# A change to a kernel

A Trainium2 kernel in raw Bass. Each change is traced through the code before it is run; then its result is given, and at the end why.

## The inputs

From the reference program:

~~~python
kernel_name = 'mk_conv_attn_hybrid_d4_conv_nhwc256_r4_23a715'
~~~

The reference program's inputs, by name, type and shape:

~~~text
x: float32 [4, 16, 16, 64]
L0_conv_wq: float32 [64, 8]
L0_conv_bq: float32 [8]
L0_conv_wk: float32 [64, 8]
L0_conv_bk: float32 [8]
L0_conv_wv: float32 [64, 64]
L0_conv_bv: float32 [64]
L0_conv_wo: float32 [64, 64]
L0_conv_bo: float32 [64]
L1_conv_wq: float32 [64, 64]
L1_conv_bq: float32 [64]
L1_conv_wk: float32 [64, 64]
L1_conv_bk: float32 [64]
L1_conv_wv: float32 [64, 64]
L1_conv_bv: float32 [64]
L1_conv_rpb: float32 [8, 13, 13]
L2_ffn_Wr: float32 [64, 8]
L2_ffn_br: float32 [8]
L2_ffn_W1: float32 [8, 64, 128]
L2_ffn_b1: float32 [8, 128]
L2_ffn_W2: float32 [8, 128, 64]
L2_ffn_b2: float32 [8, 64]
L2_ffn_gamma: float32 [64]
L2_ffn_beta: float32 [64]
L3_attn_att_w: float32 [192]
L3_attn_z_w: float32 [64, 128]
L3_attn_z_b: float32 [64]
L3_attn_r_w: float32 [64, 128]
L3_attn_r_b: float32 [64]
L3_attn_f_w: float32 [64, 128]
L3_attn_f_b: float32 [64]
L3_ffn_gate_w: float32 [64, 8]
L3_ffn_gate_b: float32 [8]
L3_ffn_w1: float32 [8, 64, 256]
L3_ffn_b1: float32 [8, 256]
L3_ffn_w2: float32 [8, 256, 64]
L3_ffn_b2: float32 [8, 64]
~~~

## The kernel

This version passes the check below. Parts that the changes do not touch are left out, as marked.

~~~python
from contextlib import ExitStack
import numpy as np
import concourse.bass as bass
from concourse import mybir
P = 128
B, HW, C = 4, 16, 64
N = HW * HW
TB = N // P
T = B * TB
C1 = C + 1
D0 = C // 8
NH, HD, WIN = 8, 8, 7
# ... lines 13 to 16 left out
GROUP = 32
# ... lines 18 to 26 left out
E2, F2, TOPK = 8, 128, 2
CAP2 = float(-(-B * N * 5 // (4 * E2)))
# ... lines 29 to 36 left out
F32, F32R, BF16, I32, U32 = (mybir.dt.float32, mybir.dt.float32r, mybir.dt.bfloat16,
# ... lines 38 to 43 left out
def columns(*pairs):
    at, where = 0, {}
    for name, width in pairs:
        where[name] = slice(at, at + width)
        at += width
    return where, at
# ... lines 50 to 58 stand in the diff
            return ctx.enter_context(nc.sbuf_tensor(name, shape, dt))
        sems = {}
        def sem(name):
            if name not in sems:
                sems[name] = ctx.enter_context(nc.semaphore(name))
            return sems[name]
        bank = [ctx.enter_context(nc.psum_tensor(f"bank{i}", [P, 512], F32)) for i in range(8)]
# ... lines 66 to 70 left out
        onesb = sb("onesb", [P, P], BF16)
# ... lines 72 to 76 left out
        def view(mem, *shape):
            at = taken.get(id(mem), 0)
            size = int(np.prod(shape[1:]))
# ... lines 80 to 84 left out
        def view16(mem, *shape):
            at = taken.get(id(mem), 0)
            size = int(np.prod(shape[1:])) // 2
# ... lines 88 to 98 left out
        ident = Cs[:, CST["ident"]]
        X = sb("X", [P, T, C])
        VX = sb("VX", [P, T, C1])
        XT = sb("XT", [C1, B * N])
# ... lines 103 to 119 left out
        part = view16(half_mem, P, 3, B * N)
# ... lines 121 to 139 left out
        ln_nm = {s: sb("ln_nm" + s, [P, T]) for s in LN}
        ln_nb = {s: sb("ln_nb" + s, [P, T]) for s in LN}
        ON_ACT = [("b", 0), ("u", 1), ("c", 0), ("d", 0)]
        XN = {s: sb("XN" + s, [P, T, C1]) for s in "abc"}
        XF = {s: sb("XF" + s, [C1, B * N]) for s in "ab"}
# ... lines 145 to 151 stand in the diff
        rdenc = sb("rdenc", [P, T])
        X3 = sb("X3", [P, T, C])
        WAs = sb("WAs", [C1, WA_W])
        W2A = view(half_mem, P, E2, C)
        msum = sb("msum", [C, B])
        mean2 = sb("mean2", [C1, B])
        lg = sb("lg", [B, 8, E2])
# ... lines 159 to 165 left out
        W1sel = view(stack_mem, C1, B * TOPK, F2)
        W2sel = view(stack_mem, P, B * TOPK, C)
        chosen = sb("chosen", [P, B * TOPK])
        b2w = sb("b2w", [C, B * TOPK, E2])
# ... lines 170 to 213 left out
        y3 = view(mid_mem, P, T, C)
# ... lines 215 to 223 left out
        def normed(engine, s, b):
            half = b // (B // 2)
            if (s, half) in ON_ACT:
                engine.wait_ge(sem("xn_act"), B // 2 * ON_ACT.index((s, half)) + b % (B // 2) + 1)
            else:
                others = sum((s, h) in ON_ACT for h in range(half))
                engine.wait_ge(sem(s + "_xn"), b + 1 - B // 2 * others)
        X1T_BANK = (0, 5, 6, 7)
        NORM_GROUPS = ((0, 1), (1, 1), (2, 2))
        UP3 = ((bank[3], bank[4]), (bank[5], bank[2]))
        TURN_Y = (bank[6], bank[3], bank[4])
        block = ctx.enter_context(nc.Block())
        o_t = out.rearrange("b (q p) c -> b p q c", p=P)
        def store_parts(queue, b, parts, at):
            queue.wait_ge(sem("qk_mid" if parts == 2 else "qk_low"), b)
            queue.dma_start(qk_parts[b - 1, at:at + parts].rearrange("i r n -> r i n"),
                            part[:, 0:parts, b * N:b * N + N]).then_inc(sem(f"parts_stored{b}"), 16)
        def load_stack(queue, b):
            queue.wait_ge(sem(f"parts_stored{b}"), 2 * 16)
            for piece in range(3):
                for side, stack in ((0, QS), (1, KSt)):
                    first = side * piece
                    rows = qk_parts[b - 1, first:first + 3].rearrange("i (d s h) n -> s (i d) (h n)", d=HD, s=2)[side]
                    queue.dma_start(stack[3 * HD * piece:3 * HD * piece + 3 * HD, b - 1, :, :]
                                    .rearrange("r h n -> r (h n)"), rows).then_inc(sem(f"stack_landed{b}"), 16)
        def final(sp):
            for b in range(0, B, 2):
                sp.wait_ge(sem("y6"), b + 2)
                for k in range(2):
                    sp.dma_start(o_t[b + k], Y6[:, TB * (b + k):TB * (b + k) + TB, :]) \
                        .then_inc(sem("out_stored"), 16)
            sp.wait_ge(sem("out_stored"), 16 * B)
        @block.sync
        def _(sp):
            sp.dma_start(XT[:, :], xt).then_inc(sem("xt_landed"), 16)
            sp.dma_start(Cs[:, :], cst).then_inc(sem("cst_landed"), 16)
            sp.dma_start(X[:, :, :], x.rearrange("b (q p) c -> p (b q) c", p=P)).then_inc(sem("x_landed"), 16)
# ... lines 261 to 266 stand in the diff
                load_stack(sp, b)
            sp.wait_ge(sem("x2_done"), B)
            sp.dma_start(W2A[:, :, :], w2a).then_inc(sem("w2a_landed"), 16)
            sp.dma_start(gb[:, :, :], lnw.unsqueeze(0).to_broadcast([P, 2, C])).then_inc(sem("gb_landed"), 16)
            sp.dma_start(W3s[:, :, :], w3).then_inc(sem("w3_landed"), 16)
            sp.dma_start(W2B[:, :, :, :], w2b).then_inc(sem("w2b_landed"), 16)
            final(sp)
        @block.gpsimd
        def _(pool):
# ... lines 276 to 283 left out
            pool.tensor_copy(identb[:, :], ident).then_inc(sem("pool_const"), 1)
            for k, (tile, value) in enumerate([
                    (XN["a"][:, :, C:C1], 1.0), (XN["c"][:, :, C:C1], 1.0), (XF["a"][C:C1, :], 1.0),
                    (XF["b"][C:C1, :], 1.0),
# ... lines 288 to 294 left out
            def group_scale(group):
                first, count = NORM_GROUPS[group]
                c = slice(first, first + count)
# ... lines 298 to 302 left out
            def low_part(b):
                c = slice(b * N, b * N + N)
                pool.wait_ge(sem("qk_mid"), b)
                pool.tensor_tensor(part[:, 2, c], qkr[:, c], part[:, 1, c], ALU.subtract).then_inc(sem("qk_low"), 1)
            group_scale(0)
            group_scale(1)
            low_part(1)
            group_scale(2)
            for b in range(2, B):
                low_part(b)
            pool.wait_ge(sem("biasK_landed"), 16)
            pool.wait_ge(sem("pool_const"), 9)
            some_heads = slice(PE_HEADS[0], NH, PE_HEADS[1] - PE_HEADS[0])
            pool.tensor_copy(bias_part[:, 0, :, :], biasK[:, some_heads, :]).then_inc(sem("bias_part"), 1)
            pool.wait_ge(sem("bias_part"), 1)
            pool.tensor_tensor(bias_rest[:, :, :], biasK[:, some_heads, :], bias_part[:, 0, :, :], ALU.subtract) \
                .then_inc(sem("bias_part"), 1)
# ... lines 320 to 325 stand in the diff
                pool.wait_ge(sem("ln_ve"), n + 1)
                pool.tensor_tensor(ln_rs[s][:, t], ln_ve[s][:, t], mhalf[:, t], ALU.pow).then_inc(sem("ln_rs"), 1)
                if (s, half) in ON_ACT:
                    pool.wait_ge(sem("ln_rs"), n + 1)
                    pool.wait_ge(sem("ln_nm"), ON_ACT.index((s, half)) + 1)
                    pool.tensor_tensor(ln_nb[s][:, t], ln_nm[s][:, t], ln_rs[s][:, t], ALU.mult) \
# ... lines 332 to 340 left out
            pool.tensor_tensor(X3b[:, :, :], X3[:, :, :], gb[:, 1, :].unsqueeze(1).to_broadcast([P, T, C]), ALU.add) \
# ... lines 342 to 349 left out
            pool.tensor_tensor(SD[:, :, :], ident.unsqueeze(1).to_broadcast([P, T, P]),
                               sid[:, :].unsqueeze(2).to_broadcast([P, T, P]), ALU.mult).then_inc(sem("sd"), 1)
            for h in range(2):
                t = slice(h * T // 2, (h + 1) * T // 2)
                if h == 0:
                    pool.wait_ge(sem("y3"), 1)
                else:
                    pool.wait_ge(sem("y3_a"), T // 2)
                pool.tensor_tensor(Y6[:, t, :], y3[:, t, :], X5[:, t, :], ALU.add).then_inc(sem("sum3"), 1)
        @block.tensor
        def _(pe):
            def keep_warm(n, idle):
                for _ in range(n):
                    pe.matmul(idle[:, :].rearrange("p (k q) -> p k q", k=4), onesb[:, :],
                              onesb[:, :].unsqueeze(1).to_broadcast([P, 4, P]), start=True, stop=True)
            pe.wait_ge(sem("onesb"), 1)
# ... lines 366 to 378 left out
            def transpose_p(b):
                for k in range(TB):
                    for q in range(TB):
                        last = pe.transpose(bank[6 + b % 2][:, k * N + q * P:k * N + q * P + P],
                                            S_P[:, b, q, k * P:k * P + P], ident)
                return last
            def attend(b, values, width):
                for k in range(TB):
                    last = pe.matmul(bank[2 + b % 2][0:width, 0:N], values[:, TB * b + k, 0:width],
                                     S_PT[:, b, k, :], start=(k == 0), stop=(k == TB - 1))
                return last
            pe.wait_ge(sem("xt_landed"), 16)
            pe.wait_ge(sem("scaled"), 1)
            for b in range(B):
                pe.matmul(bank[b][0:C1, 0:N], A0[:, :], XT[:, b * N:b * N + N], start=True, stop=True) \
                    .then_inc(sem("g0_p"), 1)
            def scores0(b):
# ... lines 396 to 398 left out
                scores(b, G0, XT).then_inc(sem("s0"), 1)
            def values0():
                pe.wait_ge(sem("wvo_s"), 1)
                for t in range(T):
                    last = pe.matmul(bank[7][:, t * C:t * C + C], XT[:, t * P:t * P + P], Wvo[:, :],
# ... lines 404 to 428 left out
            def turn_x1(b):
                pe.wait_ge(sem("x1"), b + 1)
                for q in range(TB):
                    last = pe.transpose(bank[X1T_BANK[b]][0:C, q * P:q * P + P], X1[:, TB * b + q, :], ident)
                last.then_inc(sem("x1t_p"), 1)
            def pair(group):
# ... lines 435 to 438 left out
                dst, at = bank[X1T_BANK[first + count - 1]], N + 3 * first
                pe.matmul(dst[0:C, at:at + 2 * count], Cs[0:C1, CST["pair"]],
                          gn_e[:, first:first + count, :].rearrange("c b k -> c (b k)"), start=True, stop=True)
                pe.matmul(dst[0:C, at + 2 * count:at + 3 * count], Cs[0:C, CST["unpair"]],
                          gn_e[0:C, first:first + count, 0], start=True, stop=True).then_inc(sem("gn_pair"), 1)
            def project0():
# ... lines 445 to 447 left out
                pe.matmul(bank[6][:, 0:N], WAs[:, WA["wk1"]], XN1[:, 0:N], start=True, stop=True) \
                    .then_inc(sem("k1_p"), 1)
                pe.matmul(bank[4][:, 0:N], WAs[:, WA["wq1"]], XN1[:, 0:N], start=True, stop=True) \
                    .then_inc(sem("q1_p"), 1)
            def project(b):
# ... lines 453 to 455 left out
                pe.matmul(bank[X1T_BANK[b]][:, N:2 * N], WAs[:, WA["wqk1"]], XN1[:, b * N:b * N + N],
                          start=True, stop=True).then_inc(sem("qk_p"), 1)
            def values1(first, end, to):
                for t in range(first, end):
                    last = pe.matmul(to[:, t * C:t * C + C], XN1[:, t * P:t * P + P], WAs[:, WA["wv1"]],
# ... lines 461 to 480 left out
            def head_rows(h):
                return slice(GROUP * (h % QUAD), GROUP * (h % QUAD) + GROUP)
            def max_bias(n):
# ... lines 484 to 487 left out
                for q in range(TB):
                    pe.matmul(bank[n % 2][:, q * SPAN:q * SPAN + SPAN], identb[:, :],
                              biasQb[:, n % NH, q * SPAN:q * SPAN + SPAN],
                              start=(q == 0), stop=False, skip_group_check=True)
            def max_direct(h, q):
                r = head_rows(h)
                return pe.matmul(bank[h % 2][:, q * SPAN:q * SPAN + SPAN], Q1[r, q * P:q * P + P],
                                 K1[r, h // QUAD, OFF[q]:OFF[q] + SPAN], start=False, stop=(q == TB - 1),
                                 skip_group_check=True)
            def exact_biases(n):
# ... lines 498 to 510 left out
                for k in range(TB):
                    for q in range(TB):
                        lo, hi = max(OFF[k], q * P), min(OFF[k] + SPAN, q * P + P)
                        pe.matmul(bank[2 + n % 2][:, k * SPAN + lo - OFF[k]:k * SPAN + hi - OFF[k]],
                                  nm1[:, b, h, q:q + 1].to_broadcast([P, P]), identb[:, lo - q * P:hi - q * P],
                                  start=(k == 0 and q == 0), stop=False, skip_group_check=True)
                if on_pe(n):
                    for i in range(2):
                        pe.matmul(bank[2 + n % 2][:, 0:TB * SPAN], identr[:, :], bias_part[:, i, PE_HEADS.index(h), :],
                                  start=False, stop=False, skip_group_check=True)
            def exact_direct(h, k):
                r = head_rows(h)
                return pe.matmul(bank[2 + h % 2][:, k * SPAN:k * SPAN + SPAN], K1[r, h // QUAD, k * P:k * P + P],
                                 Q1[r, OFF[k]:OFF[k] + SPAN], start=False, stop=(k == TB - 1),
                                 skip_group_check=True)
# ... lines 526 to 547 left out
            def max_stacked(n):
# ... lines 549 to 552 left out
                for q in range(TB):
                    last = pe.matmul(bank[n % 2][:, q * SPAN:q * SPAN + SPAN], QS[:, b - 1, h, q * P:q * P + P],
                                     KSt[:, b - 1, h, OFF[q]:OFF[q] + SPAN], start=False, stop=(q == TB - 1),
                                     skip_group_check=True)
                last.then_inc(sem("mx1"), 1)
            def exact_stacked(n):
                b, h = divmod(n, NH)
                exact_biases(n)
                for k in range(TB):
                    last = pe.matmul(bank[2 + n % 2][:, k * SPAN:k * SPAN + SPAN], KSt[:, b - 1, h, k * P:k * P + P],
                                     QS[:, b - 1, h, OFF[k]:OFF[k] + SPAN], start=False, stop=(k == TB - 1),
                                     skip_group_check=True)
                last.then_inc(sem("s1"), 1)
            def attend1(quad):
# ... lines 567 to 573 left out
                for k in range(TB):
                    for g in range(QUAD):
                        h = QUAD * half + g
                        last = pe.matmul(bank[4 + b % 2][32 * g:32 * g + VW, c0 + OFF[k]:c0 + OFF[k] + SPAN],
                                         V1[:, TB * b + k, h, :],
                                         P1[:, (b * NH + h) % (2 * QUAD), k * SPAN:k * SPAN + SPAN],
                                         start=(k == 0), stop=(k == TB - 1), skip_group_check=True)
                last.then_inc(sem("av1"), 1)
            def turn1(b):
# ... lines 583 to 587 left out
                for q in range(TB):
                    for g in range(2):
                        j = q * 2 + g
                        last = pe.transpose(bank[6][:, j * P:j * P + P],
                                            CT1[:, b % 2, g * N + q * P:g * N + q * P + P], ident)
# ... lines 593 to 624 left out
            def features(s, b, i):
                normed(pe, s, b)
                for q in range(TB):
                    last = pe.transpose(bank[i][0:C, q * P:q * P + P], XN[s][:, TB * b + q, 0:C], ident)
                last.then_inc(sem(s + "_xf_p"), 1)
            def self_attention_c(lhs, hand_on, warm, middle):
                for i in range(B + 5):
                    keep_warm(warm.get(i, 0), bank[7])
                    if 0 <= i - 2 < B:
                        b = i - 2
                        pe.wait_ge(sem("c_lhs"), b + 1)
                        if b >= 2:
                            pe.wait_ge(sem("att_exp"), 2 * (b - 1))
# ... lines 638 to 645 stand in the diff
                        b = i - 3
                        pe.wait_ge(sem("c_pn"), 2 * b + 2)
                        if b >= 2:
                            pe.wait_ge(sem("att_pt"), b - 1)
                        transpose_p(b).then_inc(sem("att_pt_p"), 1)
                    if 0 <= i - 4 < B:
                        b = i - 4
# ... lines 653 to 659 stand in the diff
                pe.wait_ge(sem("a_exp"), b + 1)
                if b == 0:
                    pe.wait_ge(sem("later_const"), 1)
                if b >= 2:
                    pe.wait_ge(sem("x3"), b - 1)
                for q in range(TB):
                    for k in range(TB):
                        last = pe.matmul(bank[2 + b % 2][:, q * C1:q * C1 + C1], S_PT[:, b, k, q * P:q * P + P],
                                         XN["a"][:, TB * b + k, :], start=(k == 0), stop=(k == TB - 1))
                last.then_inc(sem("a_ct"), 1)
            for i in range(B + 2):
# ... lines 671 to 673 left out
                if i < B:
# ... lines 675 to 678 left out
                    features("a", i, i % 2)
                if 0 <= i - 1 < B:
# ... lines 681 to 686 left out
                    scores(b, XF["a"], XF["a"]).then_inc(sem("a_s"), 1)
# ... lines 688 to 690 left out
            for b in range(B):
                features("b", b, b)
# ... lines 693 to 695 left out
            pe.matmul(bank[4][0:B, 0:E2], mean2[:, :], WAs[:, WA["wr"]], start=True, stop=True) \
# ... lines 697 to 699 left out
            pe.matmul(bank[5][0:B, 0:E2], loads1[:, :], lg[:, 1, :], start=True, stop=True) \
# ... lines 701 to 706 left out
            for i in range(B + 2):
                if i < B:
# ... lines 709 to 712 left out
                    for k in range(TOPK):
                        last = pe.matmul(bank[b][:, k * N:k * N + N], W1sel[:, TOPK * b + k, :],
                                         XF["b"][:, b * N:b * N + N], start=True, stop=True)
# ... lines 716 to 729 left out
                if 0 <= i - 2 < B:
# ... lines 731 to 734 left out
                    for q in range(TB):
                        last = pe.transpose(bank[6 + b % 2][:, q * C:q * C + C], UT[:, b * N + q * P:b * N + q * P + P],
                                            ident[0:C, 0:C])
                    last.then_inc(sem("u_turned"), 1)
            def middle_c(b):
                pe.wait_ge(sem("c_xf"), b + 1)
                if b >= 2:
                    pe.wait_ge(sem("c_lhs"), b - 1)
                pe.matmul(bank[2 + b % 2][0:C1, 0:N], WAs[:, WA["y3"]], XF["c"][:, b * N:b * N + N],
                          start=True, stop=True).then_inc(sem("c_lhs_p"), 1)
# ... lines 745 to 758 stand in the diff
            self_attention_c(LHSc, hand_on_c, WARM["c_steps"], middle_c)
            for i in range(B + 2):
                if i < B:
                    if i < 2:
                        pe.wait_ge(sem("tanh"), 2 * (i + 3))
# ... lines 764 to 767 left out
                    features("d", i, i)
                if i >= 2:
                    pe.wait_ge(sem("d_xf"), i - 1)
                    for t in range(TB * (i - 2), TB * (i - 1)):
                        last = pe.matmul(bank[4][:, t * E3:t * E3 + E3], XF["d"][:, t * P:t * P + P],
                                         WAs[:, WA["gate"]], start=True, stop=True)
# ... lines 774 to 778 left out
            last = pe.matmul(bank[5][:, 0:T * E3], prefixb[:, :], flat, start=True, stop=False, skip_group_check=True)
            for back in range(1, T):
                last = pe.matmul(bank[5][:, back * E3:T * E3], onesb[:, :], flat[:, 0:(T - back) * E3],
                                 start=False, stop=(back == T - 1), skip_group_check=True)
# ... lines 783 to 785 left out
            for t in range(T):
                pe.wait_ge(sem("g3"), t + 1)
                if t == 0:
                    pe.wait_ge(sem("xl"), 1)
                for c, (at, width) in enumerate(chunks):
                    last = pe.matmul(bank[c][:, 0:width], XHL[:, t, :, :].rearrange("p k c -> p (k c)"),
                                     G3[:, t % 3, at:at + width], start=(t == 0), stop=(t == T - 1))
                last.then_inc(sem("gathered"), 1)
                if t == 4:
                    pe.wait_ge(sem("onesb"), 2)
# ... lines 796 to 800 left out
            def turn_y(group):
                first, end = GROUPS[group]
                if group == 0:
                    pe.wait_ge(sem("sb"), 2)
                pe.wait_ge(sem("yt"), group + 2)
                for i in range(first, end):
                    last = pe.transpose(TURN_Y[group][:, (i - first) * P:(i - first) * P + P],
                                        YT[:, i * P:i * P + P], ident)
# ... lines 809 to 820 left out
            for q in range(PAIRS + 1):
# ... lines 822 to 836 left out
                if q >= 1:
# ... lines 838 to 846 left out
                    for k in range(2):
                        for r in range(2):
                            last = pe.matmul(bank[f % 2][r * C:r * C + C, 0:CAP3], W2B[:, 2 * f + r, k, :],
                                             H3[:, (2 * f + r) % 4, k, :], start=(k == 0), stop=(k == 1),
                                             skip_group_check=True)
# ... lines 852 to 866 left out
        def _(act):
            act.dma_start(W8[:, :], w8).then_inc(sem("w8_landed"), 16)
            act.dma_start(W0s[:, :], w0).then_inc(sem("w0_landed"), 16)
            act.wait_ge(sem("a0"), 1)
            act.activation(A0[:, :], bank[6][0:C1, 0:C1], ACT.Copy, scale=float(D0) ** -0.5) \
                .then_inc(sem("scaled"), 1)
            for b in range(B):
                act.wait_ge(sem("g0_p"), b + 1)
                act.activation(G0[:, b * N:b * N + N], bank[b][0:C1, 0:N], ACT.Copy).then_inc(sem("g0"), 1)
# ... lines 876 to 881 left out
            def turned_p0(b):
                act.wait_ge(sem("pt0_p"), b + 1)
                act.activation(S_PT[:, b, :, :].rearrange("p k q -> p (k q)"), bank[6 + b % 2][:, :], ACT.Copy) \
# ... lines 885 to 889 left out
            def keys1():
                act.wait_ge(sem("k1_p"), 1)
                for s in range(NH // QUAD):
                    act.activation(K1[:, s, :], bank[6][:, 0:N], ACT.Copy,
                                   scale=Cs[:, CST["half"]][:, s:s + 1]).then_inc(sem("k1"), 1)
            def high_part(b):
                act.wait_ge(sem("qk_p"), b)
                act.activation(part[:, 0, b * N:b * N + N], bank[X1T_BANK[b]][:, N:2 * N], ACT.Copy) \
                    .then_inc(sem("part_high"), 1)
            def values1(first, end, of):
                act.wait_ge(sem("v1_p"), 1 + (first > 0))
                act.activation(V1[:, first:end, :, 0:HD],
                               of[:, first * C:end * C].rearrange("p (t h d) -> p t h d", t=end - first, h=NH),
                               ACT.Copy).then_inc(sem("v1"), 1)
            exp0(0)
            act.wait_ge(sem("vx_p"), 1)
            act.activation(VX[:, :, 0:C], bank[7][:, :].rearrange("p (t c) -> p t c", t=T), ACT.Copy) \
# ... lines 907 to 918 left out
            wq = WAs[:, WA["wqk1"]].rearrange("c (d s h) -> c d s h", d=HD, s=2)[:, :, 0, :]
            act.activation(wq, wq, ACT.Copy, scale=float(HD) ** -0.5).then_inc(sem("scaled"), 1)
            normed0(1)
            for n in range(B * NH + LAG + 2):
# ... lines 923 to 945 left out
                if m >= 0 and m % NH == NH - 1:
# ... lines 947 to 950 left out
                    act.activation(CT1[:, b % 2, :], bank[4 + b % 2][:, :], ACT.Copy).then_inc(sem("ct1"), 1)
            def apply_act(s, src, half):
                act.wait_ge(sem("ln_nb"), ON_ACT.index((s, half)) + 1)
                for t in range(half * T // 2, (half + 1) * T // 2):
                    last = act.activation(XN[s][:, t, 0:C], src[:, t, :], ACT.Identity,
# ... lines 956 to 958 left out
            def attention_act_c(nm, dn, ct, width):
                for i in range(B + 6):
                    if i < B:
                        act.wait_ge(sem("c_xf_p"), i + 1)
                        act.activation(XF["c"][0:C, i * N:i * N + N], bank[i % 2][0:C, 0:N], ACT.Copy) \
                            .then_inc(sem("c_xf"), 1)
                    if 0 <= i - 1 < B:
                        b = i - 1
                        act.wait_ge(sem("c_lhs_p"), b + 1)
                        act.activation(LHSc[:, b * N:b * N + N], bank[2 + b % 2][0:C1, 0:N], ACT.Copy) \
                            .then_inc(sem("c_lhs"), 1)
                    if 0 <= i - 2 < B:
                        b = i - 2
                        act.wait_ge(sem("att_nm"), b + 1)
                        for q in range(TB):
                            t = TB * b + q
# ... lines 975 to 984 stand in the diff
                        act.wait_ge(sem("gates"), b + 1)
                        g = bank[b % 2][:, 0:TB * 3 * C].rearrange("p (q f) -> p q f", q=TB)
                        t = slice(TB * b, TB * b + TB)
                        act.activation(th[:, t, 0:C], g[:, :, 0:C], ACT.Tanh).then_inc(sem("tanh"), 1)
                        act.activation(th[:, t, C:3 * C], g[:, :, C:3 * C], ACT.Tanh, scale=0.5) \
                            .then_inc(sem("tanh"), 1)
            for i in range(B + 1):
                if i < B:
                    act.wait_ge(sem("a_xf_p"), i + 1)
                    act.activation(XF["a"][0:C, i * N:i * N + N], bank[i % 2][0:C, 0:N], ACT.Copy) \
# ... lines 995 to 1001 left out
            for b in range(B):
                act.wait_ge(sem("b_xf_p"), b + 1)
                act.activation(XF["b"][0:C, b * N:b * N + N], bank[b][0:C, 0:N], ACT.Copy, accum_out=msum[:, b:b + 1]) \
                    .then_inc(sem("b_xf"), 1)
            act.wait_ge(sem("r_nm"), 1)
            act.activation(lg[:, 0, :], bank[4][0:B, 0:E2], ACT.Exp, bias=col[:, 0:1], accum_out=col[:, 1:2]) \
# ... lines 1008 to 1020 left out
            for i in range(0, B * TOPK, TOPK):
                e = act.value_load(slot_e[0:1, i:i + 1], min_val=0, max_val=E2 - 1)
                act.activation(W1sel[:, i, :], WAs[:, bass.ds(e * F2, F2)], ACT.Copy).then_inc(sem("sel_a"), 1)
                act.activation(W2sel[:, i, :], w2flat[:, bass.ds(e * C, C)], ACT.Copy, scale=tw[:, i:i + 1]) \
                    .then_inc(sem("sel_a"), 1)
            for b in range(B):
                act.wait_ge(sem("up2"), b + 1)
                act.activation(H2[:, b, :], bank[b][:, :], ACT.Gelu).then_inc(sem("gelu"), 1)
            act.wait_ge(sem("table"), 1)
# ... lines 1030 to 1036 stand in the diff
                act.activation(XF["d"][0:C, b * N:b * N + N], bank[b][0:C, 0:N], ACT.Copy).then_inc(sem("d_xf"), 1)
            for b in range(B):
                normed(act, "d", b)
                act.activation(XHL[:, TB * b:TB * b + TB, 0, :], XN["d"][:, TB * b:TB * b + TB, 0:C], ACT.Copy) \
                    .then_inc(sem("xh"), 1)
            act.wait_ge(sem("d3"), 1)
            act.activation(ex3[:, :, :], d3[:, :, :], ACT.Exp).then_inc(sem("ex3"), 1)
            act.wait_ge(sem("sb_p"), 1)
            for h in range(2):
                act.activation(SB[:, h * 512:h * 512 + 512], bank[6 + h][:, :], ACT.Copy).then_inc(sem("sb"), 1)
            act.wait_ge(sem("gathered"), T)
            for c, at, width in ((0, 0, 512), (2, 1024, 256)):
                act.activation(XB[:, at:at + width], bank[c][:, 0:width], ACT.Copy).then_inc(sem("xb"), 1)
            def y_high(group):
                first, end = GROUPS[group]
                act.wait_ge(sem("y_turned"), group + 1)
                act.activation(YHL[:, 2 * first:2 * end, 0, :],
                               TURN_Y[group][:, 0:(end - first) * P].rearrange("p (j c) -> p j c", c=C), ACT.Copy) \
# ... lines 1055 to 1072 left out
            for k in range(2):
                act.activation(ZT[:, k * 256:k * 256 + 256], bank[6][:, k * 256:k * 256 + 256], ACT.Copy) \
                    .then_inc(sem("zt"), 1)
            act.wait_ge(sem("z_turned"), 2)
            for q in range(T // 2):
                t = T // 2 + q
                act.activation(y3[:, t, :], bank[1][:, q * C:q * C + C], ACT.Copy, scale=gate3[:, t:t + 1]) \
                    .then_inc(sem("y3_a"), 1)
            for h in range(2):
                t = slice(h * T // 2, (h + 1) * T // 2)
                if h == 0:
                    act.wait_ge(sem("y3"), 1)
                else:
                    act.wait_ge(sem("y3_a"), T // 2)
                act.activation(wild3[:, t, :], y3[:, t, :], ACT.Abs, scale=0.0).then_inc(sem("wild3"), 1)
        @block.vector
        def _(dve):
# ... lines 1090 to 1096 left out
            dve.memset(onesb[:, :], 1.0).then_inc(sem("onesb"), 1)
            dve.wait_ge(sem("onesb"), 1)
            dve.tensor_copy(onesf[:, :], onesb[:, :]).then_inc(sem("onesb"), 1)
# ... lines 1100 to 1120 left out
            def group_moments(group):
                first, count = NORM_GROUPS[group]
                t = slice(first, first + count)
# ... lines 1124 to 1129 left out
            def group_variance(group):
                first, count = NORM_GROUPS[group]
                t = slice(first, first + count)
# ... lines 1133 to 1139 left out
            def lower_parts(b):
                c = slice(b * N, b * N + N)
                dve.wait_ge(sem("part_high"), b)
                dve.tensor_tensor(qkr[:, c], bank[X1T_BANK[b]][:, N:2 * N], part[:, 0, c], ALU.subtract) \
                    .then_inc(sem("qk_rest"), 1)
                dve.wait_ge(sem("qk_rest"), b)
                dve.tensor_copy(part[:, 1, c], qkr[:, c]).then_inc(sem("qk_mid"), 1)
# ... lines 1147 to 1162 left out
            def maxima(n):
                dve.wait_ge(sem("mx1"), n + 1)
                dve.tensor_reduce(nm1[:, n // NH, n % NH, :],
                                  bank[n % 2][:, 0:TB * SPAN].rearrange("p (q k) -> p q k", q=TB),
                                  AX.X, ALU.max, negate=True).then_inc(sem("nm1"), 1)
            def biased(n):
                dve.wait_ge(sem("s1"), n + 1)
                if n == 0:
                    dve.wait_ge(sem("biasK_landed"), 16)
                if n >= 3:
                    dve.wait_ge(sem("p1"), n - 2)
                dve.tensor_tensor(U1[:, n % 3, :], bank[2 + n % 2][:, 0:TB * SPAN], biasK[:, n % NH, :], ALU.add) \
                    .then_inc(sem("u1"), 1)
            def finish1_reciprocal(b):
                dve.wait_ge(sem("turn1"), b + 1)
                v = bank[6][:, :].rearrange("p (j g w) -> p j g w", j=2 * TB, g=4)
                counted(dve.reciprocal(rz1[:, b % 2, :, :], v[:, :, :, HD]))
            def finish1_divide(b):
                v = bank[6][:, :].rearrange("p (j g w) -> p j g w", j=2 * TB, g=4)
                dve.wait_ge(sem("vector_step"), steps[0])
                dve.tensor_tensor(ctx1[:, b % 2, :, :, :], v[:, :, :, 0:HD],
                                  rz1[:, b % 2, :, :].unsqueeze(3).to_broadcast([P, 2 * TB, 4, HD]), ALU.mult) \
# ... lines 1185 to 1200 left out
            def aggregate(s, k):
                blocks, n = blocks_of(s, k)
                t = slice(blocks[0], blocks[-1] + 1)
# ... lines 1204 to 1215 left out
            def apply(s, src, k):
# ... lines 1217 to 1219 left out
                for t in blocks:
                    last = dve.tensor_scalar(XN[s][:, t, 0:C], src[:, t, :], ln_mv[s][:, t, 0:1], ln_rs[s][:, t:t + 1],
                                             ALU.subtract, ALU.mult)
# ... lines 1223 to 1268 left out
            def maxima_c(b):
                dve.wait_ge(sem("att_s"), b + 1)
                t = slice(TB * b, TB * b + TB)
                rows = bank[4 + b % 2][:, :].rearrange("p (q k) -> p q k", q=TB)
                dve.tensor_reduce(nmaxc[:, t], rows, AX.X, ALU.max, negate=True).then_inc(sem("att_nm"), 1)
# ... lines 1274 to 1297 left out
            dve.tensor_reduce(col[:, 0:1], bank[4][0:B, 0:E2], AX.X, ALU.max, negate=True).then_inc(sem("r_nm"), 1)
# ... lines 1299 to 1302 left out
            then(dve.reciprocal(lg[:, 2, :], bank[5][0:B, 0:E2]))
# ... lines 1304 to 1313 left out
            id4 = ident[0:B, 0:B].unsqueeze(2).to_broadcast([B, B, TOPK])
            dve.tensor_tensor(spread[:, 1, :, :], top_i[:, 0:TOPK].unsqueeze(1).to_broadcast([B, B, TOPK]), id4,
# ... lines 1316 to 1319 left out
            dve.tensor_tensor(spread[:, 0, :, :], lg[:, 7, 4:4 + TOPK].unsqueeze(1).to_broadcast([B, B, TOPK]), id4,
# ... lines 1321 to 1329 left out
            for i in range(1, B * TOPK, TOPK):
                e = dve.value_load(slot_e[0:1, i:i + 1], min_val=0, max_val=E2 - 1)
                dve.tensor_copy(W1sel[:, i, :], WAs[:, bass.ds(e * F2, F2)]).then_inc(sem("sel_v"), 1)
                dve.tensor_scalar(W2sel[:, i, :], w2flat[:, bass.ds(e * C, C)], tw[:, i:i + 1], None, ALU.mult) \
                    .then_inc(sem("sel_v"), 1)
            cube = [C, B * TOPK, E2]
            e_no = Cs[0:C, CST["expert"]].rearrange("p (i e) -> p i e", i=B * TOPK)
            then(dve.tensor_tensor(b2w[:, :, :], e_no, chosen[0:C, :].unsqueeze(2).to_broadcast(cube), ALU.is_equal))
            then(dve.tensor_tensor(b2w[:, :, :], b2w[:, :, :], tw[0:C, :].unsqueeze(2).to_broadcast(cube), ALU.mult))
            then(dve.tensor_tensor(b2w[:, :, :], b2w[:, :, :], WAs[0:C, WA["b2"]].unsqueeze(1).to_broadcast(cube),
# ... lines 1340 to 1342 left out
            for i in range(B + 1):
# ... lines 1344 to 1350 left out
                if i >= 1:
                    b = i - 1
                    dve.wait_ge(sem("u_turned"), b + 1)
                    dve.tensor_tensor(U[:, TB * b:TB * b + TB, :],
                                      bank[6 + b % 2][:, 0:TB * C].rearrange("p (q c) -> p q c", q=TB),
                                      XN["b"][:, TB * b:TB * b + TB, 0:C], ALU.add).then_inc(sem("u"), 1)
                if i == B - 1:
                    stats("u", U, "u", B // 2, 0)
            def x4_of(half):
                t = slice(half * T // 2, (half + 1) * T // 2)
# ... lines 1361 to 1363 left out
                normed(dve, "u", B // 2 * (half + 1) - 1)
                then(dve.tensor_tensor(un[:, t, :], XN["u"][:, t, 0:C], gb[:, 0, :].unsqueeze(1).to_broadcast(wide),
# ... lines 1366 to 1374 left out
            def x5_of(b):
                t = slice(TB * b, TB * b + TB)
                dve.wait_ge(sem("tanh"), 2 * b + 2)
                dve.scalar_tensor_tensor(out=gm[:, t, 0:C], in0=th[:, t, C:2 * C], scalar=1.0,
                                         in1=XN["c"][:, t, 0:C], op0=ALU.add, op1=ALU.mult)
# ... lines 1380 to 1384 left out
            for i in range(2, B + 5):
# ... lines 1386 to 1391 left out
                if i - 2 < B:
                    b = i - 2
                    dve.wait_ge(sem("att_exp"), 2 * b + 2)
                    then(dve.reciprocal(rdenc[:, TB * b:TB * b + TB], denc[:, TB * b:TB * b + TB]))
# ... lines 1396 to 1403 left out
            def per_expert(v):
                return v.unsqueeze(2).to_broadcast([P, T, E3])
# ... lines 1406 to 1409 left out
            dve.tensor_tensor(d3[:, :, :], rows, per_expert(mx3[:, :]), ALU.subtract).then_inc(sem("d3"), 1)
# ... lines 1411 to 1421 left out
            dve.tensor_tensor(XHL[:, :, 1, :], XN["d"][:, :, 0:C], XHL[:, :, 0, :].bitcast(F32), ALU.subtract) \
# ... lines 1423 to 1432 left out
            for t in range(T):
                if t >= 3:
                    dve.wait_ge(sem("gathered"), t - 2)
                dve.tensor_scalar(G3[:, t % 3, :], iota_f[:, :], sid[:, t:t + 1], None, ALU.is_equal) \
                    .then_inc(sem("g3"), 1)
# ... lines 1438 to 1444 left out
            dve.wait_ge(sem("sb"), 2)
# ... lines 1446 to 1451 left out
            def y_low(group):
                first, end = GROUPS[group]
                j = slice(2 * first, 2 * end)
                dve.wait_ge(sem("yh"), group + 1)
                dve.tensor_tensor(YHL[:, j, 1, :], TURN_Y[group][:, 0:(end - first) * P].rearrange("p (j c) -> p j c", c=C),
                                  YHL[:, j, 0, :].bitcast(F32), ALU.subtract).then_inc(sem("yl"), 1)
# ... lines 1458 to 1476 left out
            halves = [slice(h * T // 2, (h + 1) * T // 2) for h in range(2)]
            dve.wait_ge(sem("z_turned"), 1)
            dve.tensor_tensor(y3[:, halves[0], :], bank[0][:, 0:T // 2 * C].rearrange("p (q c) -> p q c", q=T // 2),
                              gate3[:, halves[0]].unsqueeze(2).to_broadcast([P, T // 2, C]), ALU.mult) \
                .then_inc(sem("y3"), 1)
            for h, t in enumerate(halves):
                if h == 0:
                    dve.wait_ge(sem("y3"), 1)
                else:
                    dve.wait_ge(sem("y3_a"), T // 2)
                then(dve.tensor_scalar(top3[:, t, :], y3[:, t, :], 0.0, 1e4, ALU.max, ALU.min))
                then(dve.scalar_tensor_tensor(out=sat3[:, t, :], in0=y3[:, t, :], scalar=0.0, in1=top3[:, t, :],
# ... lines 1489 to 1494 left out
def pack(pairs, where, rows, width):
    a = np.zeros((rows, width), np.float32)
# ... lines 1497 to 1499 left out
def with_bias(w, b):
    return np.concatenate([w, b[None, :]], 0)
def feature_side_head(wq, wk):
    both = [w.reshape(-1, NH, HD).swapaxes(1, 2) for w in (wq, wk)]
    return np.stack(both, 2).reshape(-1, 2 * NH * HD)
def by_row_group(w):
    groups = np.zeros((w.shape[0], QUAD, GROUP // HD, HD), np.float32)
    groups[:, :, 0:NH // QUAD, :] = w.reshape(-1, NH // QUAD, QUAD, HD).swapaxes(1, 2)
    return groups.reshape(-1, P)
def bias_tables(rpb):
    q = np.full((P, NH, TB, SPAN), MASKED, np.float32)
    k = np.full((P, NH, TB, SPAN), MASKED, np.float32)
    start = np.array([window_start(i) for i in range(HW)])
    n = np.arange(N)
# ... lines 1514 to 1516 left out
    full = np.full((NH, N, N), MASKED, np.float32)
    qi, ki = np.nonzero(ok)
# ... lines 1519 to 1522 left out
    return q.reshape(P, NH, TB * SPAN), k.reshape(P, NH, TB * SPAN)
def kernel(**inputs):
    import concourse.bacc as bacc
    from concourse.bass_utils import run_bass_kernel_spmd
    a = {k: np.ascontiguousarray(np.asarray(v)) for k, v in inputs.items()}
    p = np.arange(P)
    pair = np.zeros((C1, C), np.float32)
# ... lines 1530 to 1532 left out
    tile, side = np.divmod(np.arange(TILES)[None], 2)
    s = p[:, None] + P * tile
    cst = pack({
        "ident": np.eye(P, dtype=np.float32),
        "prefix": (p[:, None] <= p[None]).astype(np.float32),
        "pair": pair,
        "unpair": -pair,
        "rev": np.tile(np.arange(E3, 0, -1, dtype=np.float32), (P, T)),
        "first": np.tile(np.arange(E3, dtype=np.float32) * CAP3, (P, T)),
        "expert": np.tile(np.arange(E3, dtype=np.float32), (P, T)),
        "fb1": a["L3_ffn_b1"].reshape(E3, 2, P).transpose(2, 0, 1).reshape(P, E3 * 2),
        "twice": np.tile(np.eye(C, dtype=np.float32), (2, 1)),
        "fb2": a["L3_ffn_b2"].reshape(PAIRS, 2 * C).T,
        "half": (p[:, None] % GROUP // HD == np.arange(2)[None]).astype(np.float32),
        "slot": ((s // CAP3 * 2 + side) * CAP3 + s % CAP3 + 1).astype(np.float32),
    }, CST, P, CST_W)
    w8 = np.concatenate([with_bias(a["L0_conv_wq"], a["L0_conv_bq"]).T,
                         with_bias(a["L0_conv_wk"], a["L0_conv_bk"]).T], 1)
    wvT = np.zeros((C1, C1), np.float32)
    wvT[:C] = with_bias(a["L0_conv_wv"], a["L0_conv_bv"]).T
    wvT[C, C] = 1.0
    w0 = pack({
        "wvT": wvT, "wo": with_bias(a["L0_conv_wo"], a["L0_conv_bo"]),
    }, W0, C1, W0_W)
    bias_q, bias_k = bias_tables(a["L1_conv_rpb"])
    att = a["L3_attn_att_w"]
    y3 = np.zeros((C1, C1), np.float32)
    y3[np.arange(C), np.arange(C)] = att[2 * C:]
    y3[C, :C] = att[C:2 * C]
    y3[:C, C] = att[:C]
    gw = np.concatenate([a["L3_attn_z_w"], a["L3_attn_r_w"], a["L3_attn_f_w"]], 0)
    gbias = np.concatenate([a["L3_attn_z_b"], a["L3_attn_r_b"], a["L3_attn_f_b"]])
    wa = pack({
        "w1": np.concatenate([a["L2_ffn_W1"].transpose(1, 0, 2).reshape(C, E2 * F2),
                              a["L2_ffn_b1"].reshape(1, E2 * F2)]),
# ... lines 1568 to 1575 stand in the diff
        "wqk1": feature_side_head(with_bias(a["L1_conv_wq"].T, a["L1_conv_bq"]),
# ... lines 1577 to 1584 stand in the diff
        "cst": cst, "bias_q": bias_q, "bias_k": bias_k,
        "lnw": np.stack([a["L2_ffn_gamma"], a["L2_ffn_beta"]]),
    }
    arrays = {k: np.ascontiguousarray(v) for k, v in arrays.items()}
    nc = bacc.Bacc("TRN2", target_bir_lowering=False, num_devices=1)
    args = {n: nc.dram_tensor(n, v.shape, F32, kind="ExternalInput").ap() for n, v in arrays.items()}
    args["out"] = nc.dram_tensor("out", (B, N, C), F32, kind="ExternalOutput").ap()
    hybrid_kernel(nc, **args)
    r = run_bass_kernel_spmd(nc, [arrays], core_ids=[0])
    return r.results[0]["out"].reshape(B, HW, HW, C)
~~~

## The check

Each version is built for the chip and then run in the instruction-level simulator with its race detector on. The run must end, and the outputs must be finite and agree with the reference within bounds. A version can fail by a data race, a semaphore race, a deadlock, NaN or inf, wrong values, a read of memory that it has not written, or a refusal by the build. The simulator fills memory that was never written with NaN and refuses most reads of bytes that still belong to an earlier tile. The race detector takes semaphore waits and drains, with what follows from them, as order. Queue order serves between TensorE's matmuls and transposes, except in the row-tile case below; on another engine it does not order a compute instruction's write after an earlier compute instruction's read, whatever the distance. It also counts as data races, when nothing orders them, two engines on one PSUM bank and 32-partition quadrant, reads included; two matmuls from different row tiles of one tiling mode into one bank and quadrant; and two Pool instructions in which different Q7 cores both read or both write the same 16 partitions, the cores being counted from each operand's start partition. A wait on an engine's compute instruction covers its earlier compute instructions. Most reads of SBUF or PSUM bytes last written under another tensor's name are refused, padding included.

## Change 1, to the kernel above

~~~diff
--- before.py
+++ after.py
@@ -50,9 +50,9 @@
 CST, CST_W = columns(("ident", P), ("prefix", P), ("pair", C), ("unpair", C), ("rev", T * E3),
                      ("first", T * E3), ("slot", 10), ("expert", T * E3), ("fb1", E3 * 2), ("twice", C), ("fb2", PAIRS), ("half", 2))
 W0, W0_W = columns(("wvT", C1), ("wo", C))
-WA, WA_W = columns(("w1", E2 * F2), ("wr", E2), ("b2", E2), ("y3", C1), ("gx", 3 * C), ("ga", 3 * C),
+WA, WA_W = columns(("w1", E2 * F2), ("wr", E2), ("b2", E2), ("y3", C1),
                    ("gate", E3), ("wq1", P), ("wk1", P), ("wv1", C), ("wqk1", 2 * C))
-def hybrid_kernel(nc, x, xt, w8, w0, wa, w3, w2a, w2b, cst, bias_q, bias_k, lnw, out):
+def hybrid_kernel(nc, x, xt, w8, w0, wa, wg, w3, w2a, w2b, cst, bias_q, bias_k, lnw, out):
     ctx = ExitStack()
     with ctx:
         def sb(name, shape, dt=F32):
@@ -145,7 +145,10 @@
         XN["u"], XN["d"] = XN["a"], XN["b"]
         XF["c"], XF["d"] = XF["a"], XF["b"]
         LHSc = G0
-        CTc = XT
+        XC = sb("XC", [P, B * N])
+        WG = sb("WG", [P, 2, 3 * C])
+        gate_bias = sb("gate_bias", [3 * GROUP, 3 * C], BF16)
+        gate_rest = sb("gate_rest", [3 * GROUP, 3 * C])
         rdena = sb("rdena", [P, T])
         nmaxc = sb("nmaxc", [P, T])
         denc = sb("denc", [P, T])
@@ -261,6 +264,7 @@
             sp.dma_start(biasQ[:, :, :], bias_q).then_inc(sem("biasQ_landed"), 16)
             sp.dma_start(WAs[:, :], wa).then_inc(sem("wa_landed"), 16)
             sp.dma_start(biasK[:, :, :], bias_k).then_inc(sem("biasK_landed"), 16)
+            sp.dma_start(WG[:, :, :], wg).then_inc(sem("wg_landed"), 16)
             for b in range(1, B):
                 store_parts(sp, b, 2, 3)
                 store_parts(sp, b, 3, 0)
@@ -320,6 +324,20 @@
             pool.wait_ge(sem("bias_part"), 2)
             pool.tensor_copy(bias_part[:, 1, :, :], bias_rest[:, :, :]).then_inc(sem("bias_part"), 1)
             pool.tensor_copy(identr[:, :], ident).then_inc(sem("bias_part"), 1)
+            pool.wait_ge(sem("wg_landed"), 16)
+            g3 = slice(0, 3 * GROUP)
+            pool.tensor_copy(gate_bias[:, :], WG[g3, 1, :]).then_inc(sem("gate_bias"), 1)
+            pool.wait_ge(sem("gate_bias"), 1)
+            pool.tensor_tensor(gate_rest[:, :], WG[g3, 1, :], gate_bias[:, :], ALU.subtract) \
+                .then_inc(sem("gate_bias"), 1)
+            pool.wait_ge(sem("gate_bias"), 2)
+            for i in range(1, 3):
+                part_i = slice(i * GROUP, i * GROUP + GROUP)
+                pool.tensor_copy(gate_bias[part_i, :], gate_rest[part_i, :]).then_inc(sem("gate_bias"), 1)
+            low = slice(2 * GROUP, 3 * GROUP)
+            pool.wait_ge(sem("gate_bias"), 4)
+            pool.tensor_tensor(gate_bias[low, :], gate_rest[low, :], gate_bias[low, :], ALU.subtract) \
+                .then_inc(sem("gate_bias"), 1)
             def rstd(s, half=0):
                 n = LN_STEPS.index((s, half * T // 2, T // 2) if s != "a" else (s, TB * half, TB))
                 t = slice(LN_STEPS[n][1], LN_STEPS[n][1] + LN_STEPS[n][2])
@@ -638,8 +656,13 @@
                         scores(b, lhs, XF["c"]).then_inc(sem("att_s"), 1)
                     if i < B:
                         if i >= 2:
-                            pe.wait_ge(sem("c_xf"), i - 1)
-                        features("c", i, i % 2)
+                            pe.wait_ge(sem("c_xc"), i - 1)
+                        normed(pe, "c", i)
+                        for q in range(TB):
+                            last = pe.matmul(bank[i % 2][:, q * P:q * P + P],
+                                             XN["c"][:, TB * i + q, 0:C].unsqueeze(1).to_broadcast([P, 2, C]), ident,
+                                             start=True, stop=True)
+                        last.then_inc(sem("c_xf_p"), 1)
                     if 0 <= i - 1 < B:
                         middle(i - 1)
                     if 0 <= i - 3 < B:
@@ -653,7 +676,7 @@
                         pe.wait_ge(sem("att_pt"), b + 1)
                         if b >= 2:
                             pe.wait_ge(sem("att_ct"), b - 1)
-                        attend(b, XN["c"], C1).then_inc(sem("att_ct_p"), 1)
+                        attend(b, XN["c"], C).then_inc(sem("att_ct_p"), 1)
                     if i >= 5:
                         hand_on(i - 5)
             def attend_a(b):
@@ -745,14 +768,15 @@
             def hand_on_c(b):
                 pe.wait_ge(sem("att_ct"), b + 1)
                 if b == 0:
-                    pe.wait_ge(sem("c_xf"), B)
+                    pe.wait_ge(sem("c_xc"), B)
+                    pe.wait_ge(sem("gate_bias"), 5)
                 if b >= 2:
                     pe.wait_ge(sem("tanh"), 2 * (b - 1))
                 for q in range(TB):
                     c = slice(b * N + q * P, b * N + q * P + P)
                     dst = bank[b % 2][:, q * 3 * C:(q + 1) * 3 * C]
-                    pe.matmul(dst, XF["c"][:, c], WAs[:, WA["gx"]], start=True, stop=False)
-                    last = pe.matmul(dst, CTc[:, c], WAs[:, WA["ga"]], start=False, stop=True)
+                    pe.matmul(dst, XC[:, c], WG[:, 0, :], start=True, stop=False)
+                    last = pe.matmul(dst, onesb[0:3 * GROUP, :], gate_bias[:, :], start=False, stop=True)
                 last.then_inc(sem("gates"), 1)
             keep_warm(WARM["c_norm"], bank[0])
             pe.wait_ge(sem("gelu"), B)
@@ -975,10 +999,13 @@
                             act.activation(S_P[:, b, q, :], bank[4 + b % 2][:, q * N:q * N + N], ACT.Exp,
                                            bias=nm[:, t:t + 1], scale=1.0,
                                            accum_out=dn[:, t:t + 1]).then_inc(sem("att_exp"), 1)
+                    if i < B:
+                        act.activation(XC[C:2 * C, i * N:i * N + N], bank[i % 2][C:2 * C, 0:N], ACT.Copy) \
+                            .then_inc(sem("c_xc"), 1)
                     if 0 <= i - 4 < B:
                         b = i - 4
                         act.wait_ge(sem("att_ct_p"), b + 1)
-                        act.activation(ct[:, b * N:b * N + N], bank[2 + b % 2][0:width, 0:N], ACT.Copy) \
+                        act.activation(ct[0:width, b * N:b * N + N], bank[2 + b % 2][0:width, 0:N], ACT.Copy) \
                             .then_inc(sem("att_ct"), 1)
                     if 0 <= i - 5 < B:
                         b = i - 5
@@ -1030,7 +1057,7 @@
             act.activation(table[:, :], mhalf[0:1, 0:1], ACT.Exp)
             apply_act("u", U, 1)
             apply_act("c", X4, 0)
-            attention_act_c(nmaxc, denc, CTc, C1)
+            attention_act_c(nmaxc, denc, XC, C)
             apply_act("d", X5, 0)
             for b in range(B):
                 act.wait_ge(sem("d_xf_p"), b + 1)
@@ -1568,8 +1595,6 @@
         "wr": with_bias(a["L2_ffn_Wr"], a["L2_ffn_br"]),
         "b2": a["L2_ffn_b2"].T,
         "y3": y3,
-        "gx": with_bias(gw[:, :C].T, gbias),
-        "ga": gw[:, C:].T,
         "gate": with_bias(a["L3_ffn_gate_w"], a["L3_ffn_gate_b"]),
         "wq1": by_row_group(with_bias(a["L1_conv_wq"].T, a["L1_conv_bq"])),
         "wk1": by_row_group(with_bias(a["L1_conv_wk"].T, a["L1_conv_bk"])),
@@ -1577,8 +1602,11 @@
                                   with_bias(a["L1_conv_wk"].T, a["L1_conv_bk"])),
         "wv1": with_bias(a["L1_conv_wv"].T, a["L1_conv_bv"]),
     }, WA, C1, WA_W)
+    wg = np.zeros((P, 2, 3 * C), np.float32)
+    wg[:C, 0], wg[C:, 0] = gw[:, C:].T, gw[:, :C].T
+    wg[0:3 * GROUP:GROUP, 1] = gbias
     arrays = {
-        "x": a["x"].reshape(B, N, C), "xt": with_bias(a["x"].reshape(B * N, C).T, np.ones(B * N, np.float32)), "w8": w8, "w0": w0, "wa": wa,
+        "x": a["x"].reshape(B, N, C), "xt": with_bias(a["x"].reshape(B * N, C).T, np.ones(B * N, np.float32)), "w8": w8, "w0": w0, "wa": wa, "wg": wg,
         "w3": np.tile(a["L3_ffn_w1"].transpose(1, 0, 2), (2, 1, 1)),
         "w2a": a["L2_ffn_W2"].transpose(1, 0, 2),
         "w2b": a["L3_ffn_w2"].reshape(E3, 2, P, C).transpose(2, 0, 1, 3),
~~~

### Trace

1. The diff, in order.
 - WA loses `gx` and `ga`; the kernel gains argument `wg`.
 - `CTc = XT` becomes `XC` [128, 1024] fp32. New are `WG` [128, 2, 192], `gate_bias` [96, 192] bf16 and `gate_rest` [96, 192] fp32.
 - SP loads `WG` and raises `wg_landed`.
 - Pool gets five instructions on semaphore `gate_bias`, placed before `rstd`.
 - PE's c features become matmuls of a doubled stationary operand into `bank[i % 2]`, all 128 rows; the reuse wait becomes `c_xc`.
 - `attend` takes width C. `hand_on_c` uses `XC`, `WG`, `onesb` and `gate_bias`.
 - ACT copies bank rows 64-127 to `XC[C:2 * C]`, raising `c_xc`; `ct` is sliced `0:width`.
 - The host packs `wg`.

2. Host values. `wg[:C, 0]` holds the attention half of `gw`, `wg[C:, 0]` the x half. XC rows 0-63 receive the attention context and rows 64-127 the features, so the pairing matches. The old `ga` had 64 rows, so row 64 of the old CTc met a zero weight and width C loses nothing. `wg[0:96:32, 1] = gbias` fills rows 0, 32 and 64.

3. Bias split. Row 0 keeps bf16(g). `gate_rest` is g minus bf16(g). Rows 32 and 64 become bf16(rest), then row 64 becomes bf16(rest minus its own old value). High, middle and low sum to g nearly exactly; other rows are zero. A ones matrix of 96 rows adds the three to each output. Both operands of that matmul are bf16. The values hold.

4. Features. Stationary `XN["c"][:, TB * i + q, 0:C]` repeated twice gives 128 columns; moving `ident` has 128. The output [128, 128] at columns 0 or 128 is XN transposed in rows 0-63 and again in 64-127. Each matmul starts and stops alone, within one 2 KiB bank. Both operands are fp32.

5. Bank reuse. For i = 0 the new quadrants 2 and 3 of bank 0 were last read by Gelu; PE waits `gelu` for B. For i = 2 PE waits `c_xc >= 1`, which ACT raises after reading rows 64-127 of bank 0; that wait also covers the earlier `c_xf` copy. For i = 3 it waits 2. Gates b = 0 come at i = 5 after `c_xc >= 4`, so both banks are free. For b = 2, `tanh >= 2` frees bank 0.

6. Could the later `c_xc` position make a cycle? PE at i = 2 waits on ACT trip 0, which has only the XF and XC copies. PE at i = 3 waits on ACT trip 1, which needs `c_lhs_p >= 1`, issued by PE at trip 1. Trip 2 of ACT also needs `att_nm >= 1`, from scores PE issues at the start of its trip 2. Every producer lies earlier, so no cycle appears.

7. XC readers. `hand_on_c(b)` waits `att_ct >= b + 1` and, from b = 0, `c_xc >= 4`: both halves of each column range are written under the name XC. `WG[:, 0]` is covered through `gate_bias >= 5`, since Pool first waited `wg_landed`. `onesb` was waited for early. The K = 128 and K = 96 matmuls both begin at row 0, so no differing row tile is visible.

8. Space. XC 4096 + WG 1536 + gate_bias 384 + gate_rest 768 − 1536 from WA gives 5248 bytes more per partition. The total stands in omitted lines and cannot be formed.

9. Pool data order. The copy raises 1 and is waited for; the subtraction raises 2 and is waited for; the two part copies raise 3 and 4; `pool.wait_ge(sem("gate_bias"), 4)` precedes the last subtraction. Read-after-write and write-after-read inside the block are all ordered.

10. Pool cores, counted from each operand's start partition as the check says. The first two instructions start at 0: cores 0-5 on partitions 0-95. Copy i = 1 starts at 32: cores 0 and 1 on 32-63. That differs from cores 2 and 3 before, but the wait for 2 separates them. Copy i = 2 starts at 64: cores 0 and 1 on 64-95, disjoint from copy i = 1. The last subtraction again uses cores 0 and 1 on 64-95, after the wait for 4.

11. What follows the last subtraction? It raises `gate_bias` to 5, and Pool never waits for 5. The next printed Pool work is `rstd`: `pool.wait_ge(sem("ln_ve"), n + 1)`, then `pool.tensor_tensor(ln_rs[s][:, t], ln_ve[s][:, t], mhalf[:, t], ALU.pow)`. Its operands start at partition 0 over 128 partitions, so core 4 reads and writes 64-79 and core 5 80-95. The subtraction has core 0 reading and writing 64-79 and core 1 80-95. Different cores both read and both write the same 16 partitions.

12. Is there an order through `ln_ve`? It comes from DVE's statistics of the first normalisation. The only wait for `gate_bias` to reach 5 is in PE's `hand_on_c`, for layer 3, far later. Nothing DVE needs for its first `ln_ve` follows from `gate_bias` reaching 5. Queue order does not serve: the Trainium skill's GPSIMD page says consecutive Pool instructions are no barrier between Q7 cores. The calls of `rstd` stand in omitted, unchanged lines, which cannot name the new semaphore's value 5 except by an unseen wait, and none is in the diff.

13. Does the tile memory need to coincide? The check words the rule by 16 partitions and includes reads against reads, so distinct tensors do not exempt the pair.

14. Weighing. Values, PSUM reuse, semaphores and data dependencies close; space stays unformed. The unordered pair is the partition-64 subtraction against the first `rstd` pow. It exists on every schedule for a detector that goes by waits, so a data race is the forecast. The doubt left is how broadly the detector applies the core rule.

Verdict before the run: it fails with a data race (chance of passing: 27 in 100).

### Result

The version was refused by the build.

~~~text
AssertionError: matmul: the stationary operand (lhsT) lowers to [[520, 128], [0, 2], [1, 64]], which must be a [K, M] pattern with exactly one free dimension (got 3 dims including the partition dim); slice or rearrange lhsT so its free dims merge (the compiler back end: "RHS AP can only have one free dimension")
  line 1620, in kernel: hybrid_kernel(nc, **args)
  line 377, in hybrid_kernel: @block.tensor
  line 783, in _: self_attention_c(LHSc, hand_on_c, WARM["c_steps"], middle_c)
  line 662, in self_attention_c: last = pe.matmul(bank[i % 2][:, q * P:q * P + P],
~~~

## Trying a fix

The build refuses the stationary operand of the c features. `XN["c"]` rows hold 8 * 65 = 520 elements, so `0:C` doubled by `to_broadcast([P, 2, C])` lowers to [[520, 128], [0, 2], [1, 64]]: steps 0 and 1 cannot merge. Change 1 wrote it. Two matmuls per q, to output rows 0 and 64, fill both halves from a plain operand. The refusal hides two faults. Change 1 adds three semaphore names, and the pool then runs dry at `sem("x4")`; later counts of `g0`, `xt_landed` and `bias_part`, whose printed increments are finished or ordered by then, replace them. `WG` is loaded after the `qk_mid` waits, which follow PE's wait for `xt_landed`. Step 11 names the other: Pool waits for its final subtraction before `rstd`.

~~~diff
--- before.py
+++ after.py
@@ -265,9 +265,9 @@
             sp.dma_start(WAs[:, :], wa).then_inc(sem("wa_landed"), 16)
             sp.dma_start(biasK[:, :, :], bias_k).then_inc(sem("biasK_landed"), 16)
-            sp.dma_start(WG[:, :, :], wg).then_inc(sem("wg_landed"), 16)
             for b in range(1, B):
                 store_parts(sp, b, 2, 3)
                 store_parts(sp, b, 3, 0)
                 load_stack(sp, b)
+            sp.dma_start(WG[:, :, :], wg).then_inc(sem("xt_landed"), 16)
             sp.wait_ge(sem("x2_done"), B)
             sp.dma_start(W2A[:, :, :], w2a).then_inc(sem("w2a_landed"), 16)
@@ -325,18 +325,20 @@
             pool.tensor_copy(bias_part[:, 1, :, :], bias_rest[:, :, :]).then_inc(sem("bias_part"), 1)
             pool.tensor_copy(identr[:, :], ident).then_inc(sem("bias_part"), 1)
-            pool.wait_ge(sem("wg_landed"), 16)
+            pool.wait_ge(sem("xt_landed"), 2 * 16)
+            pool.wait_ge(sem("bias_part"), 4)
             g3 = slice(0, 3 * GROUP)
-            pool.tensor_copy(gate_bias[:, :], WG[g3, 1, :]).then_inc(sem("gate_bias"), 1)
-            pool.wait_ge(sem("gate_bias"), 1)
+            pool.tensor_copy(gate_bias[:, :], WG[g3, 1, :]).then_inc(sem("bias_part"), 1)
+            pool.wait_ge(sem("bias_part"), 5)
             pool.tensor_tensor(gate_rest[:, :], WG[g3, 1, :], gate_bias[:, :], ALU.subtract) \
-                .then_inc(sem("gate_bias"), 1)
-            pool.wait_ge(sem("gate_bias"), 2)
+                .then_inc(sem("bias_part"), 1)
+            pool.wait_ge(sem("bias_part"), 6)
             for i in range(1, 3):
                 part_i = slice(i * GROUP, i * GROUP + GROUP)
-                pool.tensor_copy(gate_bias[part_i, :], gate_rest[part_i, :]).then_inc(sem("gate_bias"), 1)
+                pool.tensor_copy(gate_bias[part_i, :], gate_rest[part_i, :]).then_inc(sem("bias_part"), 1)
             low = slice(2 * GROUP, 3 * GROUP)
-            pool.wait_ge(sem("gate_bias"), 4)
+            pool.wait_ge(sem("bias_part"), 8)
             pool.tensor_tensor(gate_bias[low, :], gate_rest[low, :], gate_bias[low, :], ALU.subtract) \
-                .then_inc(sem("gate_bias"), 1)
+                .then_inc(sem("bias_part"), 1)
+            pool.wait_ge(sem("bias_part"), 9)
             def rstd(s, half=0):
                 n = LN_STEPS.index((s, half * T // 2, T // 2) if s != "a" else (s, TB * half, TB))
@@ -657,10 +659,10 @@
                     if i < B:
                         if i >= 2:
-                            pe.wait_ge(sem("c_xc"), i - 1)
+                            pe.wait_ge(sem("g0"), B + i - 1)
                         normed(pe, "c", i)
                         for q in range(TB):
-                            last = pe.matmul(bank[i % 2][:, q * P:q * P + P],
-                                             XN["c"][:, TB * i + q, 0:C].unsqueeze(1).to_broadcast([P, 2, C]), ident,
-                                             start=True, stop=True)
+                            for r in range(2):
+                                last = pe.matmul(bank[i % 2][r * C:r * C + C, q * P:q * P + P],
+                                                 XN["c"][:, TB * i + q, 0:C], ident, start=True, stop=True)
                         last.then_inc(sem("c_xf_p"), 1)
                     if 0 <= i - 1 < B:
@@ -769,6 +771,6 @@
                 pe.wait_ge(sem("att_ct"), b + 1)
                 if b == 0:
-                    pe.wait_ge(sem("c_xc"), B)
-                    pe.wait_ge(sem("gate_bias"), 5)
+                    pe.wait_ge(sem("g0"), 2 * B)
+                    pe.wait_ge(sem("bias_part"), 9)
                 if b >= 2:
                     pe.wait_ge(sem("tanh"), 2 * (b - 1))
@@ -1002,5 +1004,5 @@
                     if i < B:
                         act.activation(XC[C:2 * C, i * N:i * N + N], bank[i % 2][C:2 * C, 0:N], ACT.Copy) \
-                            .then_inc(sem("c_xc"), 1)
+                            .then_inc(sem("g0"), 1)
                     if 0 <= i - 4 < B:
                         b = i - 4
~~~

Each stationary operand has one free dim, and the name count returns to that of the passing kernel. ACT raises `g0` four times early and four more in layer 3; Pool raises `bias_part` four times, then five. The second increment of `xt_landed` follows the first through PE and `qk_mid`, so earlier waits stay safe. Pool now stalls until the stacks are issued, which need only its earlier `low_part`. Unseen uses of these names and the space total remain as risks. Chance of passing: 77 in 100.

The patched version passed the check.

The run confirms the whole patch (not run on a chip). It cures the refusal: both copies of the features are still made. The shortage of semaphores and the Pool hazard show in no printed run, and no run tested those hunks alone. The shared names rest on left-out lines holding no conflicting use. `WG` now loads after the stacks instead of before them, so `rstd`, which already stood behind the wait for `WG`, now also comes after the stacks are issued.

## Why change 1 failed

The deciding rule comes from the builder's message: a stationary operand is a [K, M] pattern with one free dimension. Before the change, `features("c", i, i % 2)` transposed the plain slice `XN[s][:, TB * b + q, 0:C]`, whose columns follow one step, so no doubled operand arose. For the semaphores, the Trainium skill's overview gives 256 per NeuronCore, of which some are reserved; how many the omitted lines use cannot be counted.

On a chip. The build refuses this version, so no program exists and nothing reaches a chip.

The trace in hindsight. Step 4 missed the fault. Its counts hold ("repeated twice gives 128 columns; moving `ident` has 128"), but it accepted the operand without writing down the steps of those columns. Step 14 then forecast a data race and weighed no refusal by the build over the operand's shape.

The kernel prints the contrast. `nm1[:, b, h, q:q + 1].to_broadcast([P, P])` is a stationary broadcast with a single free dimension. `XHL[:, t, :, :].rearrange("p k c -> p (k c)")` is merged before use. The broadcast with two free dimensions in `keep_warm` stands on the moving side.

Steps 10 to 12 named another fault, the last `gate_bias` subtraction unordered against the first `rstd`. No run shows whether the check would have reported it, since the build stopped first. The patched version orders that pair with `pool.wait_ge(sem("bias_part"), 9)` before `rstd`. Step 1 noted the new semaphores but no step weighed their number. Space, left open by step 8, held in the patched version.

To carry over. When a change gives a matmul a broadcast or sliced stationary operand, write out its step and count pairs and check that the free dimensions merge into one; the right number of columns is not enough.
